# A change to a kernel

A Trainium2 kernel in raw Bass. Each change is traced through the code before it is run; then its result is given, and at the end why.

## The inputs

The reference program's inputs, by name, type and shape:

~~~text
L0_attn_x: float32 [4, 512, 128]
L0_attn_W_q: float32 [128, 128]
L0_attn_b_q: float32 [128]
L0_attn_W_k: float32 [128, 128]
L0_attn_b_k: float32 [128]
L0_attn_W_v: float32 [128, 128]
L0_attn_b_v: float32 [128]
L0_attn_W_o: float32 [128, 128]
L0_attn_b_o: float32 [128]
L0_ffn_ln1_g: float32 [128]
L0_ffn_ln1_b: float32 [128]
L0_ffn_ln2_g: float32 [128]
L0_ffn_ln2_b: float32 [128]
L0_ffn_wq: float32 [128, 128]
L0_ffn_bq: float32 [128]
L0_ffn_wk: float32 [128, 128]
L0_ffn_bk: float32 [128]
L0_ffn_wv: float32 [128, 128]
L0_ffn_bv: float32 [128]
L0_ffn_wo: float32 [128, 128]
L0_ffn_bo: float32 [128]
L0_ffn_gate_w: float32 [128, 8]
L0_ffn_gate_b: float32 [8]
L0_ffn_w1: float32 [8, 128, 512]
L0_ffn_b1: float32 [8, 512]
L0_ffn_w2: float32 [8, 512, 128]
L0_ffn_b2: float32 [8, 128]
L1_attn_w_in: float32 [384, 128]
L1_attn_b_in: float32 [384]
L1_attn_w_out: float32 [128, 128]
L1_attn_b_out: float32 [128]
L1_ffn_wi_w: float32 [512, 128]
L1_ffn_wo_w: float32 [128, 512]
L1_ffn_lora_As: float32 [8, 16, 128]
L1_ffn_lora_Bs: float32 [8, 512, 16]
L1_ffn_top_k_indices: int32 [2]
L1_ffn_top_k_values: float32 [2]
~~~

## The kernel

This version passes the check below. Parts that the changes do not touch are left out, as marked.

~~~python
from contextlib import ExitStack
import concourse.bass as bass
from concourse import mybir
F32 = mybir.dt.float32
BF16 = mybir.dt.bfloat16
I32 = mybir.dt.int32
ALU = mybir.AluOpType
ACT = mybir.ActivationFunctionType
AX = mybir.AxisListType.X
P = 128
NB, S = 4, 512
TB = S // P
H, DH = 16, 8
E, F = 8, 512
FB = F // P
TOPK = 2
RANK = 16
EPS = 1e-5
SCALE = float(1.0 / DH ** 0.5)
MASKED = -1e30
NPROD = 6
KROWS = NPROD * DH
MROWS = 3
QPART = [0, 0, 0, 1, 1, 2]
KPART = [0, 1, 2, 0, 1, 0]
UNITS = 8
LEAD = 3
NPT = 8
PLAN = {
    (0, 0): ["stats+"], (0, 1): ["norm+"], (0, 2): ["hT+"], (0, 3): ["q+"],
    (1, 1): ["m1"], (1, 2): ["k+"], (1, 3): ["v+"],
    (3, 1): ["m2"], (3, 3): ["o0"],
    (5, 1): ["m3"], (5, 3): ["o1"],
    (7, 1): ["m0+"], (7, 3): ["o2"],
}
HEADJOBS = ["stats", "norm", "hT", "q", "k", "v"]
TAIL = ["o3", "onT", "out"]
NOBANK = ("stats", "norm")
def bank_jobs():
    order = []
    for u in range(UNITS):
        for k in range(4):
            order += [j for j in PLAN.get((u, k), []) if j.rstrip("+") not in NOBANK]
    return order + TAIL
BANK = bank_jobs()
BANKHEAD = ["hT", "q", "k", "v", "m0"]
def program(nc, d):
    with ExitStack() as ctx:
        def sb(name, shape, dt=F32):
            return ctx.enter_context(nc.sbuf_tensor(name, shape, dt))
        def sem(name):
            return ctx.enter_context(nc.semaphore(name))
        ps = ctx.enter_context(nc.psum_tensor("ps", [P, 8, 512], F32))
        SH = 7
        shared = ps[:, SH, :]
        shared_t = shared.rearrange("p (i c) -> p i c", c=P)
        pv_bank = ps[:, 6, :]
        NT = TB * (NB + 1)
        x = sb("x", [P, NT, P])
# ... lines 60 to 62 left out
        mv = sb("mv", [P, TB, 2])
        rstd = sb("rstd", [P, TB])
        rstd2 = sb("rstd2", [P, TB])
        lntmp = sb("lntmp", [P, TB])
        minus_half = sb("minus_half", [P, TB])
        hT = sb("hT", [P, S])
        q32 = sb("q32", [P, 2, S])
        rem = sb("rem", [P, 2, S])
        parts = sb("parts", [P, 2, 3, S], BF16)
        qs = [sb(f"qs{i}", [P, H // 2, S], BF16) for i in range(2)]
        ks = [sb(f"ks{i}", [P, H // 2, S], BF16) for i in range(2)]
        va = [sb(f"va{i}", [P, TB, H, 32]) for i in range(2)]
        negm = sb("negm", [P, 2, 2, 2, TB])
        mrem = sb("mrem", [P, 2, 2, TB])
        mpart = sb("mpart", [P, 2, 3, 2 * TB], BF16)
        mrow = sb("mrow", [2 * 3 * 2 * TB, P], BF16)
        pt = sb("pt", [P, NPT, 1024])
        ot = sb("ot", [P, S])
        rc = sb("rc", [P, TB, 4])
# ... lines 82 to 96 left out
        bvb = sb("bvb", [P, 3, P])
        bob = sb("bob", [P, 3, P])
        gcol = sb("gcol", [P, 4])
        w1 = sb("w1", [P, E, F])
        w2 = sb("w2", [P, E, FB, P])
        b1c = sb("b1c", [P, E, FB])
        b2r = sb("b2r", [E, P])
        gw = sb("gw", [P, E])
        gbb = sb("gbb", [P, E])
        hTa = sb("hTa", [P, NB, S])
        logit = sb("logit", [P, TB, E])
        lmax = sb("lmax", [P, TB])
        pref_i = sb("pref_i", [P, TB, E], I32)
        pref = sb("pref", [P, TB, E])
        score = sb("score", [P, TB, E])
        smax = sb("smax", [P, TB])
        oneh = sb("oneh", [P, TB, E])
        ohT = sb("ohT", [E, NB, S])
        ohTb = sb("ohTb", [E, NB, S], BF16)
        pick = sb("pick", [E, E, P], BF16)
        ohs = sb("ohs", [E, S])
        relu = pt[:, 0, :].rearrange("p (a c) -> p a c", a=2)
        fold = pt[:, 1, :].rearrange("p (a c) -> p a c", a=2)
        mid = pt[:, 2:4, :].rearrange("p a (b c) -> p (a b) c", b=2)
        wi_raw = pt[:, 4, 0:F].rearrange("p (a c) -> p a c", c=P)
        wo_raw = pt[:, 4, F:2 * F]
        loA = pt[0:RANK, 5, 0:TOPK * P].rearrange("p (a c) -> p a c", a=TOPK)
        loB = pt[:, 5, F:F + TOPK * FB * RANK].rearrange("p (a b c) -> p a b c", a=TOPK, b=FB)
        loBT = pt[0:RANK, 6, :].rearrange("p (a c) -> p a c", a=TOPK)
        wiT = pt[:, 7, 0:F]
        wk = sb("wk", [P, TOPK, F])
        wo2 = sb("wo2", [P, FB, P])
        idx = sb("idx", [1, TOPK], I32)
        tkv = sb("tkv", [P, TOPK])
# ... lines 131 to 133 left out
        lora_loaded = sem("lora_loaded")
        const_done = sem("const_done")
        set_dve = sem("set_dve")
        set_pe = sem("set_pe")
# ... lines 138 to 146 left out
        qk_loaded = [sem("qk_loaded0"), sem("qk_loaded1")]
# ... lines 148 to 150 left out
        m_loaded = sem("m_loaded")
# ... lines 152 to 172 left out
        W = [
# ... lines 174 to 180 left out
        ORDER = [("attn", 0), ("moe", None), ("attn", 1), ("attn", 0), ("moe", None), ("ffn", None),
                 ("attn", 2), ("ffn", None)]
        ATTN_LN, ATTN_BANK = NB + 1, len(BANKHEAD) + NB * len(BANK)
        ATTN_HALVES, ATTN_QUADS = NB * UNITS + LEAD, NB * 4 + 1
        SETUP_BANK = 3 + 2 * TOPK
        ONE = 1
# ... lines 187 to 218 left out
        def tiles(t, b):
            return t[:, bass.ds(b * TB, TB), :] if not isinstance(b, int) else t[:, b * TB:(b + 1) * TB, :]
        def tile(t, b, j):
            return t[:, b * TB + j, :]
        def wait(eng, s, n):
            if not isinstance(n, int) or n > 0:
                eng.wait_ge(s, n)
        def apart(eng, s, n):
            wait(eng, s, n)
            if not isinstance(n, int):
                eng.sem_inc(stood_apart, 1)
        block = ctx.enter_context(nc.Block())
        def ln_stats(v, b, n, src, x_ready):
            if x_ready is not None:
                v.wait_ge(x_done, x_ready)
            wait(v, ln_x, n)
            for j in range(TB):
                v.bn_stats(stats[:, j, :], tile(src, b, j)).then_inc(ln_stat, 1)
            apart(v, ln_stat, n * 8 + 4)
            for j in range(TB):
                v.bn_aggr(mv[:, j, :], stats[:, j, :]).then_inc(ln_stat, 1)
        def ln_pool(g, n, twice):
            def step(i):
                return n * 7 + i
# ... lines 243 to 260 left out
        def ln_norm(v, b, n, bank_n, src, keep):
            v.wait_ge(ln_rstd, n * 7 + 7)
            if bank_n is not None:
                wait(v, bank_full, bank_n)
            if keep:
                for j in range(TB):
                    v.tensor_scalar(tile(res, b, j), tile(src, b, j), mv[:, j, 0:1], rstd[:, j:j + 1],
                                    ALU.subtract, ALU.mult).then_inc(h_kept, 1)
            for j in range(TB):
                ins = v.tensor_scalar(lnx[:, j, :], tile(src, b, j), mv[:, j, 0:1], rstd2[:, j:j + 1],
                                      ALU.subtract, ALU.mult)
            ins.then_inc(ln_x, 1)
        def transpose_ln(pe, n, bank_n):
            pe.wait_ge(ln_x, n + 1)
            wait(pe, bank_free, bank_n)
            for j in range(TB):
                ins = pe.transpose(shared_t[:, j, :], lnx[:, j, :], identf[:, :])
            ins.then_inc(bank_full, 1)
        def numbers(cnt, b, par):
            return dict(b=b, par=par, ln=b + cnt["ln"], half=b * UNITS + cnt["half"], quad=b * 4 + cnt["quad"],
                        unit=b * UNITS + cnt["attn"] * NB * UNITS, prep=b + cnt["prep"],
                        x_ready=b + (cnt["xd"] - NB + 1) if cnt["xd"] else None, ot=b * 4 + (cnt["attn"] * NB * 4 + ONE),
                        kept=b * TB + cnt["kept"],
                        xd=b + cnt["xd"])
        def bank_number(cnt, job, b):
            return b * len(BANK) + (cnt["bank"] + len(BANKHEAD) + BANK.index(job))
        def pass1_tile(pe, w, N, g, hf, r):
            s, i = r // TB, r % TB
            n = (N["half"] + 2 * g + hf) * 8 + r
            t, lo = 2 * g + hf, 64 * s
            q, k = qs[N["par"]], ks[N["par"]]
            width = (i + 1) * P if w["causal"] else S
            wait(pe, max_done, n - 1)
            ins = pe.matmul(ps[:, r % 2, 0:width], q[lo:lo + KROWS, t, i * P:(i + 1) * P],
                            k[lo:lo + KROWS, t, 0:width], start=True, stop=not w["causal"])
            if w["causal"]:
                ins = pe.matmul(ps[:, r % 2, i * P:width], identb[:, :], mask_q[:, :], start=False, stop=True)
            ins.then_inc(p1_ready, 1)
        def rowmax_tile(v, w, N, g, hf, r):
            s, i = r // TB, r % TB
            n = (N["half"] + 2 * g + hf) * 8 + r
            width = (i + 1) * P if w["causal"] else S
            v.wait_ge(p1_ready, n + 1)
            v.tensor_reduce(negm[:, g % 2, s, hf, i:i + 1], ps[:, r % 2, 0:width], AX, ALU.max,
                            negate=True).then_inc(max_done, 1)
        def split_max(g_, N, g, bank_n):
            n = (N["quad"] + g) * 4
            apart(g_, max_done, (N["half"] + 2 * g + 2) * 8)
            apart(g_, m_parts, n)
# ... lines 310 to 312 left out
            apart(g_, m_parts, n + 1)
            g_.tensor_tensor(rem_, src, mpart[:, :, 0, :], ALU.subtract).then_inc(m_parts, 1)
            apart(g_, m_parts, n + 2)
            g_.tensor_copy(mpart[:, :, 1, :], rem_).then_inc(m_parts, 1)
            apart(g_, m_parts, n + 3)
            g_.tensor_tensor(mpart[:, :, 2, :], rem_, mpart[:, :, 1, :], ALU.subtract).then_inc(m_parts, 1)
        def store_max(g_, N, g, bank_n):
            apart(g_, bank_free, bank_n + 1)
            for s in range(2):
                g_.dma_start(qs[N["par"]][64 * s + KROWS:64 * s + KROWS + MROWS, 2 * g:2 * g + 2, :],
                             mrow[24 * s:24 * s + 24, :]).then_inc(m_loaded, 16)
        def slot_cols(w, hf, kb):
            q0 = kb * P if w["causal"] else 0
            if w["causal"]:
                at = {0: 0, 1: S, 2: 0, 3: S - 2 * P}[kb]
            else:
                at = (kb % 2) * S
            return at, at + S - q0, q0
        def slot_width(w, hf):
            return slot_cols(w, hf, 2 * hf + 1)[1]
        def pass2_slot(pe, w, N, u, k):
            g, hf = u // 2, u % 2
            t, lo = 2 * g + k // 2, 64 * (k % 2)
            n = (N["unit"] + u) * 4 + k
            q, kk = qs[N["par"]], ks[N["par"]]
            flat = ps[:, 2 + 2 * (k % 2):4 + 2 * (k % 2), :].rearrange("p a c -> p (a c)")
            if k == 0 and hf == 0:
                pe.wait_ge(m_loaded, (N["quad"] + g + 1) * 32)
            wait(pe, exp_done, (n - 1 if u or k else n) + ONE)
            rows = KROWS + MROWS
            for kb in (2 * hf, 2 * hf + 1):
                a, z, q0 = slot_cols(w, hf, kb)
                ins = pe.matmul(flat[:, a:z], kk[lo:lo + rows, t, kb * P:(kb + 1) * P], q[lo:lo + rows, t, q0:S],
                                start=True, stop=not w["causal"])
                if w["causal"]:
                    ins = pe.matmul(flat[:, a:a + P], identb[:, :], mask_k[:, :], start=False, stop=True)
            ins.then_inc(p2_ready, 1)
        def exp_slot(a, w, N, u, k):
            n = (N["unit"] + u) * 4 + k
            flat = ps[:, 2 + 2 * (k % 2):4 + 2 * (k % 2), :].rearrange("p a c -> p (a c)")
            width = slot_width(w, u % 2)
            a.wait_ge(p2_ready, n + 1)
            if k == 0:
                wait(a, pv_done, N["unit"] + max(u - 1, 0) + ONE)
            a.activation(pt[:, (u % 2) * 4 + k, 0:width], flat[:, 0:width], ACT.Exp).then_inc(exp_done, 1)
        def pv_blocks(pe, w, N, u, second):
            g, hf = u // 2, u % 2
            kb = 2 * hf + second
            a, z, q0 = slot_cols(w, hf, kb)
            if not second:
                pe.wait_ge(exp_done, (N["unit"] + u + 1) * 4 + ONE)
                if hf == 0:
                    wait(pe, ot_ready, N["ot"] + g)
            for j in range(4):
                ins = pe.matmul(pv_bank[32 * j:32 * j + 32, q0:S], va[N["par"]][:, kb, 4 * g + j, :],
                                pt[:, hf * 4 + j, a:z], start=(kb == 0), stop=(kb == TB - 1))
            if second:
                ins.then_inc(pv_done, 1)
        def pe_job(pe, w, cnt, N, job, bn):
            if job == "hT":
                transpose_ln(pe, N["ln"], bn)
            elif job in ("q", "k"):
                wait(pe, bank_free, bn)
                pe.matmul(shared, w["wq" if job == "q" else "wk"], hT[:, :], start=True, stop=True).then_inc(bank_full, 1)
            elif job == "v":
                wait(pe, bank_free, bn)
                for i in range(TB):
                    ins = pe.matmul(shared_t[:, i, :], hT[:, i * P:(i + 1) * P], w["wv"], start=True, stop=True)
                ins.then_inc(bank_full, 1)
            elif job[0] == "m":
                g = int(job[1])
                pe.wait_ge(m_parts, (N["quad"] + g) * 4 + 4)
                apart(pe, bank_free, bn)
                pe.transpose(shared[0:48, 0:P // 2].bitcast(BF16), mpart[:, :, :, :].rearrange("p s r c -> p (s r c)"),
                             identb[:, :]).then_inc(bank_full, 1)
            elif job in ("o0", "o1", "o2", "o3"):
                pe.wait_ge(ot_ready, N["ot"] + int(job[1]) + 1)
                wait(pe, bank_free, bn)
                for i in range(TB):
                    ins = pe.transpose(shared_t[:, i, :], ot[:, i * P:(i + 1) * P], identf[:, :])
                ins.then_inc(bank_full, 1)
            elif job == "onT":
                wait(pe, bank_free, bn)
                for i in range(TB):
                    ins = pe.transpose(shared_t[:, i, :], on[:, i, :], identf[:, :])
                ins.then_inc(bank_full, 1)
            elif job == "out":
                wait(pe, bank_free, bn)
                for i in range(TB):
                    ins = pe.matmul(shared_t[:, i, :], onT[:, i * P:(i + 1) * P], w["wo"], start=True, stop=True)
                ins.then_inc(bank_full, 1)
        def act_job(a, w, cnt, N, job, bn):
# ... lines 405 to 407 left out
            elif job in ("q", "k"):
                c_ = 0 if job == "q" else 1
                col = 2 * w["n"] + c_
                a.wait_ge(bank_full, bn + 1)
                wait(a, split_done, (N["prep"] - 1) * 6 + 3 * c_ + 3)
                a.activation(q32[:, c_, :], shared, ACT.Identity, bias=bcols[:, col:col + 1],
                             scale=SCALE if job == "q" else 1.0).then_inc(bank_free, 1)
                a.wait_ge(bank_free, bn + 1)
                for hv in range(2):
                    wait(a, qk_loaded[hv], N["prep"] * (4 * NPROD * 16))
                a.activation(parts[:, c_, 0, :], q32[:, c_, :], ACT.Copy).then_inc(hi_done, 1)
            elif job[0] == "m":
                a.wait_ge(bank_full, bn + 1)
                wait(a, m_loaded, (N["quad"] + int(job[1])) * 32)
                a.activation(mrow[:, :], shared[0:48, 0:P // 2].bitcast(BF16), ACT.Copy).then_inc(bank_free, 1)
            elif job == "onT":
                a.wait_ge(bank_full, bn + 1)
                a.activation(onT[:, :], shared, ACT.Copy).then_inc(bank_free, 1)
        def ot_copy(a, N, u):
            g = u // 2
            a.wait_ge(pv_done, N["unit"] + u + 1 + ONE)
            a.activation(ot[:, :], pv_bank, ACT.Copy).then_inc(ot_ready, 1)
        def dve_job(v, w, cnt, N, job, bn):
# ... lines 431 to 434 left out
            elif job == "v":
                v.wait_ge(bank_full, bn + 1)
                v.tensor_tensor(va[N["par"]][:, :, :, 0:DH],
                                shared_t.rearrange("p i (h e) -> p i h e", e=DH),
                                bvb[:, w["n"]:w["n"] + 1, :].rearrange("p o (h e) -> p o h e", e=DH)
                                .broadcast_to([P, TB, H, DH]), ALU.add).then_inc(bank_free, 1)
            elif job in ("o0", "o1", "o2", "o3"):
                g = int(job[1])
                v.wait_ge(bank_full, bn + 1)
                o4 = shared_t.rearrange("p i (j e) -> p i j e", e=32)
                v.reciprocal(rc[:, :, :], o4[:, :, :, DH]).then_inc(rc_done, 1)
                v.wait_ge(rc_done, N["ot"] - ONE + g + 1)
                v.tensor_tensor(on[:, :, 32 * g:32 * g + 32].rearrange("p i (j e) -> p i j e", e=DH),
# ... lines 448 to 450 left out
            elif job == "out":
# ... lines 452 to 458 left out
                if w["nan_guard"]:
                    v.tensor_scalar(upd2[:, :, :], upd[:, :, :], 0.0, None, ALU.max).then_inc(guard_done, 1)
                    v.wait_ge(guard_done, N["b"] * 2 + 1)
                    v.scalar_tensor_tensor(upd[:, :, :], upd[:, :, :], 0.0, upd2[:, :, :], ALU.min,
                                           ALU.add).then_inc(guard_done, 1)
                    v.wait_ge(guard_done, N["b"] * 2 + 2)
                v.tensor_tensor(dst, dst, upd[:, :, :], ALU.add).then_inc(x_done, 1)
                v.wait_ge(x_done, N["xd"] + 1)
        def pool_job(g_, w, cnt, N, job, bn):
            if job == "norm":
                ln_pool(g_, N["ln"], w["moe"])
            elif job in ("q", "k"):
                c_ = 0 if job == "q" else 1
                n = N["prep"] * 6 + 3 * c_
                apart(g_, hi_done, N["prep"] * 2 + c_ + 1)
                g_.tensor_tensor(rem[:, c_, :], q32[:, c_, :], parts[:, c_, 0, :], ALU.subtract).then_inc(split_done, 1)
                apart(g_, split_done, n + 1)
                g_.tensor_copy(parts[:, c_, 1, :], rem[:, c_, :]).then_inc(split_done, 1)
                apart(g_, split_done, n + 2)
                g_.tensor_tensor(parts[:, c_, 2, :], rem[:, c_, :], parts[:, c_, 1, :],
# ... lines 479 to 482 left out
        def walk(eng, w, cnt, b, par, scores, job_fn, unit_end=None):
            N, M = numbers(cnt, b, par), numbers(cnt, b + 1, 1 - par)
            for u in range(UNITS):
                for k in range(4):
                    if scores:
                        scores(N, M, u, k)
                    for job in PLAN.get((u, k), []):
                        lead, name = job.endswith("+"), job.rstrip("+")
                        at = "hT+" if name in NOBANK else job
                        job_fn(eng, w, cnt, M if lead else N, name, bank_number(cnt, at, b))
                if unit_end:
                    unit_end(N, M, u)
        def head(eng, w, cnt, job_fn):
            N = numbers(cnt, 0, 0)
            for name in HEADJOBS:
                at = "hT" if name in NOBANK else name
                job_fn(eng, w, cnt, N, name, cnt["bank"] + BANKHEAD.index(at))
            return N
        def lead_of(N, M, u):
            h = u + LEAD
            return (N, h // 2, h % 2) if h < UNITS else (M, (h - UNITS) // 2, h % 2)
        def attention_pe(pe, w, cnt):
            wait(pe, y_free, cnt["y"])
            N0 = head(pe, w, cnt, pe_job)
            for h in range(LEAD):
                if h == 0:
                    pe.wait_ge(qk_loaded[0], (N0["prep"] + 1) * (4 * NPROD * 16))
                for r in range(8):
                    pass1_tile(pe, w, N0, h // 2, h % 2, r)
            pe_job(pe, w, cnt, N0, "m0", cnt["bank"] + BANKHEAD.index("m0"))
            def scores(N, M, u, k):
                pass2_slot(pe, w, N, u, k)
                L, g, hf = lead_of(N, M, u)
                if k == 0 and hf == 0 and g in (0, 2):
                    pe.wait_ge(qk_loaded[g // 2], (L["prep"] + 1) * (4 * NPROD * 16))
                for r in (2 * k, 2 * k + 1):
                    pass1_tile(pe, w, L, g, hf, r)
                if k in (1, 3) and u > 0:
                    pv_blocks(pe, w, N, u - 1, k == 3)
            with pe.Fori(0, NB // 2) as i:
                for par in range(2):
                    b = i * 2 + par
                    walk(pe, w, cnt, b, par, scores, pe_job)
                    N = numbers(cnt, b, par)
                    pv_blocks(pe, w, N, UNITS - 1, False)
                    pv_blocks(pe, w, N, UNITS - 1, True)
                    for job in TAIL:
                        pe_job(pe, w, cnt, N, job, bank_number(cnt, job, b))
        def attention_dve(v, w, cnt):
            N0 = head(v, w, cnt, dve_job)
            wait(v, m_parts, N0["quad"] * 4)
            for h in range(LEAD):
                for r in range(8):
                    rowmax_tile(v, w, N0, h // 2, h % 2, r)
            def scores(N, M, u, k):
                L, g, hf = lead_of(N, M, u)
                for r in (2 * k, 2 * k + 1):
                    if k == 0 and r == 0 and hf == 0:
                        wait(v, m_parts, (L["quad"] + g - 1) * 4)
                    rowmax_tile(v, w, L, g, hf, r)
            with v.Fori(0, NB // 2) as i:
                for par in range(2):
                    b = i * 2 + par
                    walk(v, w, cnt, b, par, scores, dve_job)
                    N = numbers(cnt, b, par)
                    for job in TAIL:
                        dve_job(v, w, cnt, N, job, bank_number(cnt, job, b))
        def attention_act(a, w, cnt):
            N0 = head(a, w, cnt, act_job)
            act_job(a, w, cnt, N0, "m0", cnt["bank"] + BANKHEAD.index("m0"))
            def scores(N, M, u, k):
                exp_slot(a, w, N, u, k)
            def unit_end(N, M, u):
                if u % 2 == 0 and u > 0:
                    ot_copy(a, N, u - 1)
            with a.Fori(0, NB // 2) as i:
                for par in range(2):
                    b = i * 2 + par
                    walk(a, w, cnt, b, par, scores, act_job, unit_end)
                    N = numbers(cnt, b, par)
                    ot_copy(a, N, UNITS - 1)
                    for job in TAIL:
                        act_job(a, w, cnt, N, job, bank_number(cnt, job, b))
        def attention_pool(g_, w, cnt):
            N0 = head(g_, w, cnt, pool_job)
            pool_job(g_, w, cnt, N0, "m0", cnt["bank"] + BANKHEAD.index("m0"))
            with g_.Fori(0, NB // 2) as i:
                for par in range(2):
                    walk(g_, w, cnt, i * 2 + par, par, None, pool_job)
        def stack(sp, N, par):
            for hv in range(2):
                for c_, dst, which in ((0, qs, QPART), (1, ks, KPART)):
                    sp.wait_ge(split_done, N * 6 + 3 * c_ + 3)
                    for s in range(2):
                        lo = 64 * s + 32 * hv
                        for p_ in range(NPROD):
                            r0 = 64 * s + DH * p_
                            sp.dma_start(dst[par][r0:r0 + DH, 4 * hv:4 * hv + 4, :],
                                         parts[lo:lo + 32, c_, which[p_], :]).then_inc(qk_loaded[hv], 16)
        def attention_sync(sp, cnt):
            stack(sp, cnt["prep"], 0)
            with sp.Fori(0, NB // 2) as i:
                for par in range(2):
                    stack(sp, i * 2 + par + 1 + cnt["prep"], 1 - par)
        def moe_pe(pe, cnt):
            def one_batch(b):
                bn = b * 3 + cnt["bank"]
                transpose_ln(pe, b + cnt["ln"], bn)
                pe.wait_ge(bank_free, bn + 1)
                for i in range(TB):
                    ins = pe.matmul(shared_t[:, i, 0:E], hT[:, i * P:(i + 1) * P], gw[:, :], start=True, stop=True)
                ins.then_inc(bank_full, 1)
                pe.wait_ge(route, (b + cnt["moe"] * NB) * 6 + 6)
                for i in range(TB):
                    ins = pe.transpose(shared_t[0:E, i, :], oneh[:, i, :], identf[:, :])
                ins.then_inc(bank_full, 1)
            with pe.Fori(0, NB) as b:
                one_batch(b)
            pe.wait_ge(max_done, (cnt["half"]) * 8)
            pe.wait_ge(bank_free, cnt["bank"] + 3 * NB)
            pe.wait_ge(hta_done, (cnt["moe"] + 1) * NB + ONE)
            with pe.Fori(0, NB) as b:
                n0 = b * (E * FB) + cnt["up"]
                m0 = b * (E * FB) + cnt["mid"]
                pe.wait_ge(ohs_done, b + (cnt["moe"] * NB + 1))
                wait(pe, y_free, b + cnt["y"])
                for i in range(TB):
                    pe.matmul(ps[:, 6, i * P:(i + 1) * P], ohs[:, i * P:(i + 1) * P], b2r[:, :],
                              start=(i == 0), stop=False, skip_group_check=True)
                def down(n):
                    e, fb = n // FB, n % FB
                    pe.wait_ge(mid_done, m0 + n + 1)
                    for i in range(TB):
                        ins = pe.matmul(ps[:, 6, i * P:(i + 1) * P], mid[:, n % 4, i * P:(i + 1) * P],
                                        w2[:, e, fb, :], start=False, stop=(n == E * FB - 1), skip_group_check=True)
                    ins.then_inc(down_done, 1)
                for n in range(E * FB):
                    e, fb = n // FB, n % FB
                    if fb == 0:
                        apart(pe, mid_done, m0 + max(n - FB, 0))
                        pe.matmul(ps[:, 4 + e % 2, :], pick[:, e, :], ohTb[:, b, :], start=True,
                                  stop=True).then_inc(mask_ready, 1)
                    if n >= 4:
                        pe.wait_ge(relu_done, b * (E * FB) + (cnt["relu"] + n - 3))
                    pe.matmul(ps[:, n % 4, :], w1[:, e, fb * P:(fb + 1) * P], hTa[:, b, :], start=True,
                              stop=True).then_inc(up_ready, 1)
                    if n >= 2:
                        down(n - 2)
                down(E * FB - 2)
                down(E * FB - 1)
        def moe_act(a, cnt):
            with a.Fori(0, NB) as b:
# ... lines 635 to 638 left out
                a.wait_ge(bank_full, bn + 3)
                a.activation(ohT[:, b, :], shared[0:E, :], ACT.Copy).then_inc(ohT_done, 1)
                a.activation(ohTb[:, b, :], shared[0:E, :], ACT.Copy).then_inc(bank_free, 1)
            with a.Fori(0, NB) as b:
                for n in range(E * FB):
                    e, fb = n // FB, n % FB
                    a.wait_ge(up_ready, b * (E * FB) + (cnt["up"] + n + 1))
                    wait(a, mid_done, b * (E * FB) + (cnt["mid"] + max(n - 1, 0)))
                    a.activation(relu[:, n % 2, :], ps[:, n % 4, :], ACT.Relu, bias=b1c[:, e, fb:fb + 1])\
                        .then_inc(relu_done, 1)
        def moe_dve(v, cnt):
            with v.Fori(0, NB) as b:
# ... lines 651 to 658 left out
                v.wait_ge(bank_free, bn + 2)
                v.tensor_reduce(lmax[:, :], logit[:, :, :], AX, ALU.max).then_inc(route, 1)
                def spread(t):
                    return t[:, :].rearrange("p (i o) -> p i o", o=1).broadcast_to([P, TB, E])
# ... lines 663 to 666 left out
                v.wait_ge(route, r + 3)
                v.tensor_reduce(smax[:, :], score[:, :, :], AX, ALU.max).then_inc(route, 1)
                v.wait_ge(route, r + 4)
                v.tensor_tensor(oneh[:, :, :], score[:, :, :], spread(smax), ALU.is_equal).then_inc(route, 2)
                v.scalar_tensor_tensor(tiles(x, b), tiles(res, b), 0.5, tiles(x, b), ALU.mult,
                                       ALU.add).then_inc(half_done, 1)
            with v.Fori(0, NB) as b:
                for n in range(E * FB):
# ... lines 675 to 677 left out
                    v.wait_ge(relu_done, b * (E * FB) + (cnt["relu"] + n + 1))
                    wait(v, down_done, b * (E * FB) + (cnt["mid"] + max(n - 3, 0)))
                    v.tensor_tensor(mid[:, n % 4, :], relu[:, n % 2, :], ps[:, 4 + e % 2, :],
                                    ALU.mult).then_inc(mid_done, 1)
# ... lines 682 to 687 left out
        def moe_pool(g_, cnt):
            with g_.Fori(0, NB) as b:
                ln_pool(g_, b + cnt["ln"], False)
                apart(g_, bank_free, b * 3 + (cnt["bank"] + 1))
                g_.tensor_copy(hTa[:, b, :], hT[:, :]).then_inc(hta_done, 1)
            with g_.Fori(0, NB) as b:
                apart(g_, ohT_done, b + (cnt["moe"] * NB + 1))
                apart(g_, down_done, b * (E * FB) + cnt["mid"])
                g_.tensor_copy(ohs[:, :], ohT[:, b, :]).then_inc(ohs_done, 1)
        def ffn_pe(pe, cnt):
            with pe.Fori(0, NB) as b:
# ... lines 699 to 701 left out
            with pe.Fori(0, NB) as b:
                m0 = b * FB + cnt["mid"]
                wait(pe, y_free, b + cnt["y"])
                def down(n):
                    pe.wait_ge(mid_done, m0 + n + 1)
                    for i in range(TB):
                        ins = pe.matmul(ps[:, 6, i * P:(i + 1) * P], mid[:, n, i * P:(i + 1) * P], wo2[:, n, :],
                                        start=(n == 0 and i == 0), stop=(n == FB - 1), skip_group_check=True)
                    ins.then_inc(down_done, 1)
                for n in range(FB):
                    for kx in range(TOPK):
                        if kx == 0:
                            wait(pe, relu_done, b * FB + (cnt["relu"] + max(n - 1, 0)))
                        else:
                            wait(pe, fold_done, b * FB + (cnt["fold"] + max(n - 1, 0)))
                        pe.matmul(ps[:, (2 * n + kx) % 4, :], wk[:, kx, n * P:(n + 1) * P], hTa[:, b, :], start=True,
                                  stop=True).then_inc(up_ready, 1)
                    if n >= 1:
                        down(n - 1)
                down(FB - 1)
        def ffn_act(a, cnt):
            with a.Fori(0, NB) as b:
                a.wait_ge(bank_full, b + (cnt["bank"] + 1))
                a.activation(hTa[:, b, :], shared, ACT.Copy).then_inc(bank_free, 1)
            with a.Fori(0, NB) as b:
                for n in range(FB):
                    a.wait_ge(up_ready, b * (FB * TOPK) + (cnt["up"] + 2 * n + 1))
                    wait(a, mid_done, b * FB + (cnt["mid"] + max(n - 1, 0)))
                    a.activation(relu[:, n % 2, :], ps[:, (2 * n) % 4, :], ACT.Relu).then_inc(relu_done, 1)
        def ffn_dve(v, cnt):
            with v.Fori(0, NB) as b:
                ln_stats(v, b, b + cnt["ln"], x, b + (cnt["xd"] - NB + 1))
                ln_norm(v, b, b + cnt["ln"], b + cnt["bank"], x, False)
            with v.Fori(0, NB) as b:
                for n in range(FB):
                    v.wait_ge(up_ready, b * (FB * TOPK) + (cnt["up"] + 2 * n + 2))
                    wait(v, mid_done, b * FB + (cnt["mid"] + max(n - 1, 0)))
                    v.tensor_scalar(fold[:, n % 2, :], ps[:, (2 * n + 1) % 4, :], 0.0, tkv[:, 1:2], ALU.max,
                                    ALU.mult).then_inc(fold_done, 1)
                    v.wait_ge(fold_done, b * FB + (cnt["fold"] + n + 1))
                    v.wait_ge(relu_done, b * FB + (cnt["relu"] + n + 1))
                    wait(v, down_done, b * FB + (cnt["mid"] + max(n - 3, 0)))
                    v.scalar_tensor_tensor(mid[:, n, :], relu[:, n % 2, :], tkv[:, 0:1], fold[:, n % 2, :], ALU.mult,
                                           ALU.add).then_inc(mid_done, 1)
# ... lines 746 to 750 left out
        def ffn_pool(g_, cnt):
            with g_.Fori(0, NB) as b:
                ln_pool(g_, b + cnt["ln"], False)
# ... lines 754 to 761 left out
        for c_, v_ in enumerate((d["L0_ffn_bq"], d["L0_ffn_bk"], d["L0_attn_b_q"], d["L0_attn_b_k"], b_in[0:P],
                                 b_in[P:2 * P])):
            o = v_.rearrange("(h t s e) -> s h e t", h=2, s=2, e=DH)
            for s in range(2):
                for hv in range(2):
                    wl.append((bcol[64 * s + 32 * hv:64 * s + 32 * hv + 32, c_:c_ + 1], o[s, hv]))
        for j, v_ in enumerate((d["L0_ffn_bv"], d["L0_attn_b_v"], b_in[2 * P:3 * P])):
            wl.append((bvb[:, j, :], v_.partition_broadcast(P)))
# ... lines 770 to 775 left out
            (w2[:, :, :, :].rearrange("p e a h -> p (e a) h"), d["L0_ffn_w2"].rearrange("e (a p) h -> p (e a) h", p=P)),
            (b1c[:, :, :].rearrange("p e a -> p (e a)"), d["L0_ffn_b1"].rearrange("e (a p) -> p (e a)", p=P)),
            (b2r[:, :], d["L0_ffn_b2"]),
            (gw[:, :], d["L0_ffn_gate_w"]),
            (gbb[:, :], d["L0_ffn_gate_b"].partition_broadcast(P)),
            (wi_raw[:, :, :], d["L1_ffn_wi_w"].rearrange("(a p) h -> p a h", p=P)),
            (wo_raw[:, :], d["L1_ffn_wo_w"]),
            (tkv[:, :], d["L1_ffn_top_k_values"].partition_broadcast(P)),
        ]
        NCONST = 23
        @block.sync
        def _(sp):
            sp.dma_start(*loads[0]).then_inc(x_loaded, 16)
            sp.dma_start(idx[:, :], d["L1_ffn_top_k_indices"].rearrange("(o k) -> o k", o=1)).then_inc(idx_loaded, 16)
            for dst, src in wl:
                sp.dma_start(dst, src, allow_slow_non_contiguous=True).then_inc(w_loaded, 16)
            sp.wait_ge(idx_loaded, 16)
            for kx in range(TOPK):
                which = sp.value_load(idx[0:1, kx:kx + 1], min_val=0, max_val=E - 1)
                sp.dma_start(loA[:, kx, :], d["L1_ffn_lora_As"][bass.ds(which, 1), :, :]
                             .rearrange("o r h -> (o r) h")).then_inc(lora_loaded, 16)
                sp.dma_start(loB[:, kx, :, :], d["L1_ffn_lora_Bs"][bass.ds(which, 1), :, :]
                             .rearrange("o (a p) r -> p (o a) r", p=P)).then_inc(lora_loaded, 16)
            sp.wait_ge(const_done, NCONST)
            for kind, w, cnt in phases:
                if kind == "attn":
                    attention_sync(sp, cnt)
            last = phases[-1][2]
            out_t = d["out"].rearrange("b (i p) h -> b p i h", p=P)
            for b in range(NB):
                sp.wait_ge(x_done, last["xd"] + b + 1)
                sp.dma_start(out_t[b], tiles(x, b)).then_inc(out_done, 16)
            sp.wait_ge(out_done, 16 * NB)
            for hv in range(2):
                sp.wait_ge(qk_loaded[hv], c["prep"] * (4 * NPROD * 16))
        @block.gpsimd
        def _(g_):
            done = [0]
            for s in credited:
                g_.sem_inc(s, ONE)
            def const(ins):
                done[0] += 1
                ins.then_inc(const_done, 1)
            const(g_.memset(identf[:, :], 0.0))
            const(g_.memset(identb[:, :], 0.0))
            const(g_.memset(mask_q[:, :], 0.0))
            const(g_.memset(mask_k[:, :], 0.0))
            const(g_.memset(pick[:, :, :], 0.0))
            for i in range(2):
                const(g_.memset(va[i][:, :, :, :], 0.0))
                const(g_.memset(ks[i][:, :, :], 1.0))
            g_.wait_ge(const_done, 9)
            const(g_.affine_select(out=identf[:, :], in_=identf[:, :], compare_op=ALU.not_equal, fill=1.0, base=0,
                                   pattern=[[-1, P]], channel_multiplier=1))
            const(g_.affine_select(out=identb[:, :], in_=identb[:, :], compare_op=ALU.not_equal, fill=1.0, base=0,
                                   pattern=[[-1, P]], channel_multiplier=1))
            const(g_.affine_select(out=mask_q[:, :], in_=mask_q[:, :], compare_op=ALU.is_ge, fill=MASKED, base=0,
                                   pattern=[[-1, P]], channel_multiplier=1))
            const(g_.affine_select(out=mask_k[:, :], in_=mask_k[:, :], compare_op=ALU.is_ge, fill=MASKED, base=0,
                                   pattern=[[1, P]], channel_multiplier=-1))
            const(g_.affine_select(out=pick[:, :, :], in_=pick[:, :, :], compare_op=ALU.not_equal, fill=1.0, base=0,
                                   pattern=[[-1, E], [0, P]], channel_multiplier=1))
            for i in range(2):
                const(g_.memset(va[i][:, :, :, DH:DH + 1], 1.0))
            const(g_.memset(minus_half[:, :], -0.5))
            const(g_.memset(x[:, TB * NB:NT, :], 0.0))
            const(g_.memset(ones_col[:, :], 1.0))
            const(g_.memset(zero_col[:, :], 0.0))
            const(g_.iota(pref_i[:, :, :], pattern=[[0, TB], [-1, E]], base=E, channel_multiplier=0))
            g_.wait_ge(const_done, 21)
            const(g_.tensor_copy(pref[:, :, :], pref_i[:, :, :]))
            g_.wait_ge(const_done, 22)
            const(g_.memset(upd2[:, 0, 0:1], 0.0))
            assert done[0] == NCONST
            g_.wait_ge(const_done, NCONST)
            for kind, w, cnt in phases:
                if kind == "attn":
                    attention_pool(g_, W[w], cnt)
                elif kind == "moe":
                    moe_pool(g_, cnt)
                else:
                    ffn_pool(g_, cnt)
            apart(g_, m_loaded, c["quad"] * 32)
        @block.vector
        def _(v):
            v.wait_ge(const_done, NCONST)
            v.wait_ge(x_loaded, 16)
            v.wait_ge(w_loaded, 16 * len(wl))
            bn = 0
            def leave(dst, src=shared):
                nonlocal bn
                v.wait_ge(bank_full, bn + 1)
                v.tensor_copy(dst, src).then_inc(bank_free, 1)
                bn += 1
            leave(wT[:, :, :].rearrange("p a c -> p (a c)"))
            v.wait_ge(bank_free, 1)
            v.tensor_copy(bcols[:, :], bcol[:, :]).then_inc(set_dve, 1)
            v.wait_ge(set_dve, 1)
            v.tensor_scalar(bcols[:, 0:6:2], bcol[:, 0:6:2], SCALE, None, ALU.mult).then_inc(set_dve, 1)
            for j, src in enumerate((wraw[:, 0, :], wraw[:, 1, :], wraw[:, 4, :], wraw[:, 5, :], wT[:, 0, :],
                                     wT[:, 1, :])):
                o = src.rearrange("p (h t s e) -> p s h e t", h=2, s=2, e=DH)
                for s in range(2):
                    for hv in range(2):
                        v.tensor_copy(wperm[:, j, 64 * s + 32 * hv:64 * s + 32 * hv + 32]
                                      .rearrange("p (e t) -> p e t", e=DH), o[:, s, hv]).then_inc(set_dve, 1)
            leave(wiT[:, :])
            leave(wo2[:, :, :].rearrange("p a c -> p (a c)"))
            for kx in range(TOPK):
                leave(loBT[:, kx, :], shared[0:RANK, :])
            for kx in range(TOPK):
                v.wait_ge(bank_full, bn + 1)
                v.tensor_tensor(wk[:, kx, :], shared, wiT[:, :], ALU.add).then_inc(bank_free, 1)
                bn += 1
            assert bn == SETUP_BANK
            for kind, w, cnt in phases:
                if kind == "attn":
                    attention_dve(v, W[w], cnt)
                elif kind == "moe":
                    moe_dve(v, cnt)
                else:
                    ffn_dve(v, cnt)
        SET_DVE = 2 + 6 * 4
        @block.scalar
        def _(a):
            a.wait_ge(const_done, NCONST)
            a.wait_ge(w_loaded, 16 * len(wl))
            a.wait_ge(set_dve, SET_DVE)
            for kind, w, cnt in phases:
                if kind == "attn":
                    attention_act(a, W[w], cnt)
                elif kind == "moe":
                    moe_act(a, cnt)
                else:
                    ffn_act(a, cnt)
        @block.tensor
        def _(pe):
            pe.wait_ge(const_done, NCONST)
            pe.wait_ge(w_loaded, 16 * len(wl))
            bn = 0
            def flip(pairs):
                nonlocal bn
                wait(pe, bank_free, bn)
                for dst, src in pairs:
                    ins = pe.transpose(dst, src, identf[:, :])
                ins.then_inc(bank_full, 1)
                bn += 1
            flip([(shared_t[:, i, :], wraw[:, 8 + i, :]) for i in range(4)])
            flip([(shared_t[:, i, :], wi_raw[:, i, :]) for i in range(FB)])
            flip([(shared_t[:, i, :], wo_raw[:, i * P:(i + 1) * P]) for i in range(FB)])
            pe.wait_ge(lora_loaded, 16 * 2 * TOPK)
            for kx in range(TOPK):
                flip([(shared_t[0:RANK, i, :], loB[:, kx, i, :]) for i in range(FB)])
            for kx in range(TOPK):
                wait(pe, bank_free, bn)
                pe.matmul(shared, loA[:, kx, :], loBT[:, kx, :], start=True, stop=True).then_inc(bank_full, 1)
                bn += 1
            pe.wait_ge(set_dve, SET_DVE)
            for kind, w, cnt in phases:
                if kind == "attn":
                    attention_pe(pe, W[w], cnt)
                elif kind == "moe":
                    moe_pe(pe, cnt)
                else:
                    ffn_pe(pe, cnt)
NAMES = ["L0_attn_x", "L0_attn_W_q", "L0_attn_b_q", "L0_attn_W_k", "L0_attn_b_k", "L0_attn_W_v", "L0_attn_b_v",
# ... lines 942 to 946 left out
def kernel(**inputs):
# ... lines 948 to 952 left out
    for name in NAMES:
        a = np.ascontiguousarray(inputs[name])
        arrays[f"in_{name}"] = a
        d[name] = nc.dram_tensor(f"in_{name}", a.shape, mybir.dt.from_np(a.dtype), kind="ExternalInput").ap()
    shape = inputs["L0_attn_x"].shape
    d["out"] = nc.dram_tensor("out_dram", shape, F32, kind="ExternalOutput").ap()
# ... lines 959 to 961 left out
~~~

## The check

Each version is built for the chip and then run in the instruction-level simulator with its race detector on. The run must end, and the outputs must be finite and agree with the reference within bounds. A version can fail by a data race, a semaphore race, a deadlock, NaN or inf, wrong values, a read of memory that it has not written, or a refusal by the build. The simulator fills memory that was never written with NaN and refuses most reads of bytes that still belong to an earlier tile.

## Change 1, to the kernel above

~~~diff
--- before.py
+++ after.py
@@ -25,6 +25,7 @@
 KPART = [0, 1, 2, 0, 1, 0]
 UNITS = 8
 LEAD = 3
+STACKED = (2 * 2 * NPROD + 2) * 16
 NPT = 8
 PLAN = {
     (0, 0): ["stats+"], (0, 1): ["norm+"], (0, 2): ["hT+"], (0, 3): ["q+"],
@@ -69,7 +70,7 @@
         q32 = sb("q32", [P, 2, S])
         rem = sb("rem", [P, 2, S])
         parts = sb("parts", [P, 2, 3, S], BF16)
-        qs = [sb(f"qs{i}", [P, H // 2, S], BF16) for i in range(2)]
+        qs = [sb(f"qs{i}", [P, 2, H // 2, S], BF16) for i in range(2)]
         ks = [sb(f"ks{i}", [P, H // 2, S], BF16) for i in range(2)]
         va = [sb(f"va{i}", [P, TB, H, 32]) for i in range(2)]
         negm = sb("negm", [P, 2, 2, 2, TB])
@@ -103,7 +104,6 @@
         b2r = sb("b2r", [E, P])
         gw = sb("gw", [P, E])
         gbb = sb("gbb", [P, E])
-        hTa = sb("hTa", [P, NB, S])
         logit = sb("logit", [P, TB, E])
         lmax = sb("lmax", [P, TB])
         pref_i = sb("pref_i", [P, TB, E], I32)
@@ -111,13 +111,15 @@
         score = sb("score", [P, TB, E])
         smax = sb("smax", [P, TB])
         oneh = sb("oneh", [P, TB, E])
-        ohT = sb("ohT", [E, NB, S])
-        ohTb = sb("ohTb", [E, NB, S], BF16)
+        mzero = sb("mzero", [MROWS, 4, S], BF16)
         pick = sb("pick", [E, E, P], BF16)
         ohs = sb("ohs", [E, S])
         relu = pt[:, 0, :].rearrange("p (a c) -> p a c", a=2)
         fold = pt[:, 1, :].rearrange("p (a c) -> p a c", a=2)
         mid = pt[:, 2:4, :].rearrange("p a (b c) -> p (a b) c", b=2)
+        hTa = pt[:, 4:6, :].rearrange("p a (b c) -> p (a b) c", b=2)
+        ohT = pt[0:E, 6:8, :].rearrange("p a (b c) -> p (a b) c", b=2)
+        ohTb = pt[0:E, 1, :].bitcast(BF16).rearrange("p (a c) -> p a c", a=NB)
         wi_raw = pt[:, 4, 0:F].rearrange("p (a c) -> p a c", c=P)
         wo_raw = pt[:, 4, F:2 * F]
         loA = pt[0:RANK, 5, 0:TOPK * P].rearrange("p (a c) -> p a c", a=TOPK)
@@ -287,12 +289,12 @@
         def pass1_tile(pe, w, N, g, hf, r):
             s, i = r // TB, r % TB
             n = (N["half"] + 2 * g + hf) * 8 + r
-            t, lo = 2 * g + hf, 64 * s
+            t = 2 * g + hf
             q, k = qs[N["par"]], ks[N["par"]]
             width = (i + 1) * P if w["causal"] else S
             wait(pe, max_done, n - 1)
-            ins = pe.matmul(ps[:, r % 2, 0:width], q[lo:lo + KROWS, t, i * P:(i + 1) * P],
-                            k[lo:lo + KROWS, t, 0:width], start=True, stop=not w["causal"])
+            ins = pe.matmul(ps[:, r % 2, 0:width], q[:, s, t, i * P:(i + 1) * P], k[:, t, 0:width], start=True,
+                            stop=not w["causal"])
             if w["causal"]:
                 ins = pe.matmul(ps[:, r % 2, i * P:width], identb[:, :], mask_q[:, :], start=False, stop=True)
             ins.then_inc(p1_ready, 1)
@@ -319,7 +321,7 @@
         def store_max(g_, N, g, bank_n):
             apart(g_, bank_free, bank_n + 1)
             for s in range(2):
-                g_.dma_start(qs[N["par"]][64 * s + KROWS:64 * s + KROWS + MROWS, 2 * g:2 * g + 2, :],
+                g_.dma_start(qs[N["par"]][64 * s + KROWS:64 * s + KROWS + MROWS, s, 2 * g:2 * g + 2, :],
                              mrow[24 * s:24 * s + 24, :]).then_inc(m_loaded, 16)
         def slot_cols(w, hf, kb):
             q0 = kb * P if w["causal"] else 0
@@ -332,17 +334,16 @@
             return slot_cols(w, hf, 2 * hf + 1)[1]
         def pass2_slot(pe, w, N, u, k):
             g, hf = u // 2, u % 2
-            t, lo = 2 * g + k // 2, 64 * (k % 2)
+            t, s = 2 * g + k // 2, k % 2
             n = (N["unit"] + u) * 4 + k
             q, kk = qs[N["par"]], ks[N["par"]]
             flat = ps[:, 2 + 2 * (k % 2):4 + 2 * (k % 2), :].rearrange("p a c -> p (a c)")
             if k == 0 and hf == 0:
                 pe.wait_ge(m_loaded, (N["quad"] + g + 1) * 32)
             wait(pe, exp_done, (n - 1 if u or k else n) + ONE)
-            rows = KROWS + MROWS
             for kb in (2 * hf, 2 * hf + 1):
                 a, z, q0 = slot_cols(w, hf, kb)
-                ins = pe.matmul(flat[:, a:z], kk[lo:lo + rows, t, kb * P:(kb + 1) * P], q[lo:lo + rows, t, q0:S],
+                ins = pe.matmul(flat[:, a:z], kk[:, t, kb * P:(kb + 1) * P], q[:, s, t, q0:S],
                                 start=True, stop=not w["causal"])
                 if w["causal"]:
                     ins = pe.matmul(flat[:, a:a + P], identb[:, :], mask_k[:, :], start=False, stop=True)
@@ -414,7 +415,7 @@
                              scale=SCALE if job == "q" else 1.0).then_inc(bank_free, 1)
                 a.wait_ge(bank_free, bn + 1)
                 for hv in range(2):
-                    wait(a, qk_loaded[hv], N["prep"] * (4 * NPROD * 16))
+                    wait(a, qk_loaded[hv], N["prep"] * STACKED)
                 a.activation(parts[:, c_, 0, :], q32[:, c_, :], ACT.Copy).then_inc(hi_done, 1)
             elif job[0] == "m":
                 a.wait_ge(bank_full, bn + 1)
@@ -506,7 +507,7 @@
             N0 = head(pe, w, cnt, pe_job)
             for h in range(LEAD):
                 if h == 0:
-                    pe.wait_ge(qk_loaded[0], (N0["prep"] + 1) * (4 * NPROD * 16))
+                    pe.wait_ge(qk_loaded[0], (N0["prep"] + 1) * STACKED)
                 for r in range(8):
                     pass1_tile(pe, w, N0, h // 2, h % 2, r)
             pe_job(pe, w, cnt, N0, "m0", cnt["bank"] + BANKHEAD.index("m0"))
@@ -514,7 +515,7 @@
                 pass2_slot(pe, w, N, u, k)
                 L, g, hf = lead_of(N, M, u)
                 if k == 0 and hf == 0 and g in (0, 2):
-                    pe.wait_ge(qk_loaded[g // 2], (L["prep"] + 1) * (4 * NPROD * 16))
+                    pe.wait_ge(qk_loaded[g // 2], (L["prep"] + 1) * STACKED)
                 for r in (2 * k, 2 * k + 1):
                     pass1_tile(pe, w, L, g, hf, r)
                 if k in (1, 3) and u > 0:
@@ -571,13 +572,17 @@
                     walk(g_, w, cnt, i * 2 + par, par, None, pool_job)
         def stack(sp, N, par):
             for hv in range(2):
-                for c_, dst, which in ((0, qs, QPART), (1, ks, KPART)):
+                for s in range(2):
+                    sp.dma_start(qs[par][64 * s + KROWS:64 * s + KROWS + MROWS, s, 4 * hv:4 * hv + 4, :],
+                                 mzero[:, :, :]).then_inc(qk_loaded[hv], 16)
+                for c_, which in ((0, QPART), (1, KPART)):
                     sp.wait_ge(split_done, N * 6 + 3 * c_ + 3)
                     for s in range(2):
                         lo = 64 * s + 32 * hv
                         for p_ in range(NPROD):
                             r0 = 64 * s + DH * p_
-                            sp.dma_start(dst[par][r0:r0 + DH, 4 * hv:4 * hv + 4, :],
+                            dst = qs[par][r0:r0 + DH, s] if c_ == 0 else ks[par][r0:r0 + DH]
+                            sp.dma_start(dst[:, 4 * hv:4 * hv + 4, :],
                                          parts[lo:lo + 32, c_, which[p_], :]).then_inc(qk_loaded[hv], 16)
         def attention_sync(sp, cnt):
             stack(sp, cnt["prep"], 0)
@@ -782,7 +787,7 @@
             (wo_raw[:, :], d["L1_ffn_wo_w"]),
             (tkv[:, :], d["L1_ffn_top_k_values"].partition_broadcast(P)),
         ]
-        NCONST = 23
+        NCONST = 26
         @block.sync
         def _(sp):
             sp.dma_start(*loads[0]).then_inc(x_loaded, 16)
@@ -807,7 +812,7 @@
                 sp.dma_start(out_t[b], tiles(x, b)).then_inc(out_done, 16)
             sp.wait_ge(out_done, 16 * NB)
             for hv in range(2):
-                sp.wait_ge(qk_loaded[hv], c["prep"] * (4 * NPROD * 16))
+                sp.wait_ge(qk_loaded[hv], c["prep"] * STACKED)
         @block.gpsimd
         def _(g_):
             done = [0]
@@ -824,7 +829,9 @@
             for i in range(2):
                 const(g_.memset(va[i][:, :, :, :], 0.0))
                 const(g_.memset(ks[i][:, :, :], 1.0))
-            g_.wait_ge(const_done, 9)
+                const(g_.memset(qs[i][:, :, :, :].rearrange("p s t c -> p (s t c)").bitcast(F32), 0.0))
+            const(g_.memset(mzero[:, :, :], 0.0))
+            g_.wait_ge(const_done, 12)
             const(g_.affine_select(out=identf[:, :], in_=identf[:, :], compare_op=ALU.not_equal, fill=1.0, base=0,
                                    pattern=[[-1, P]], channel_multiplier=1))
             const(g_.affine_select(out=identb[:, :], in_=identb[:, :], compare_op=ALU.not_equal, fill=1.0, base=0,
@@ -842,9 +849,9 @@
             const(g_.memset(ones_col[:, :], 1.0))
             const(g_.memset(zero_col[:, :], 0.0))
             const(g_.iota(pref_i[:, :, :], pattern=[[0, TB], [-1, E]], base=E, channel_multiplier=0))
-            g_.wait_ge(const_done, 21)
+            g_.wait_ge(const_done, 24)
             const(g_.tensor_copy(pref[:, :, :], pref_i[:, :, :]))
-            g_.wait_ge(const_done, 22)
+            g_.wait_ge(const_done, 25)
             const(g_.memset(upd2[:, 0, 0:1], 0.0))
             assert done[0] == NCONST
             g_.wait_ge(const_done, NCONST)
~~~

### Trace

1. The diff, in order.
- `STACKED = (2*2*6 + 2)*16` = 416, a new count for `qk_loaded`.
- `qs[i]` goes from [P,8,512] to [P,2,8,512] BF16.
- `hTa`, `ohT` and `ohTb` leave their own buffers for `pt` slots 4-5, 6-7 and 1; `mzero` [3,4,512] BF16 is new.
- `pass1_tile` and `pass2_slot` contract over all 128 partitions, from plane `s`.
- `store_max` writes plane `s`.
- Waits on `qk_loaded` in `act_job`, `attention_pe` and the sync tail use `STACKED`.
- `stack` issues two `mzero` DMAs at the start of each `hv`, before `sp.wait_ge(split_done, ...)`.
- `NCONST` is 26; constant waits become 12, 24 and 25; memsets for `qs` and `mzero` are added.

2. Space, per partition. Each `qs` was 8*512*2 = 8192 bytes and is now 16384, so two add 16384. `mzero` adds 4096. Removed are `hTa` 8192, `ohT` 8192 and `ohTb` 4096. Growth is zero, so space closes.

3. Constant counts. The first group was 5 + 2*2 = 9; it is now 5 + 2*3 + 1 = 12. The total is 23 + 3 = 26, and the late waits become 24 and 25. Every engine that goes on to use `qs` waits for `NCONST`. The FP32 view of `qs` has an even BF16 count. Closed.

4. Does the wider contraction keep the values? For s = 0, plane 0 holds Q in rows 0-47, its maxima in rows 48-50, and zeros in rows 51-127. `ks` holds K in rows 0-47 and 64-111 and ones elsewhere, all written. Zero times finite K is zero. Pass 2 adds the three maximum parts times one. Pass 1 now reads rows 48-50 as well, so they must be zero then; that is the purpose of `mzero`. Within one batch, `store_max` of group g follows `max_done` for both tiles of g, so it touches t = 2g, 2g+1 only after their pass 1. The values hold if the zero DMAs land at the right time.

5. Aliases in `pt`. `ohTb` takes 4*512*2 = 4096 bytes of slot 1, exactly one slot; `fold` uses that slot only in ffn. `relu` is slot 0 and `mid` slots 2-3, disjoint from `hTa` at 4-5 and `ohT` at 6-7. Can a late `exp` or PV read from attention meet a moe write? Batch `out` jobs come after the last `pv_blocks` on PE, and moe routing follows new `bank_full` counts from PE behind them. For the following attention, its `exp` writes need `p2_ready`, issued by PE after the moe matmuls; the last `ohT` read precedes `ohs_done`, awaited by PE. ffn after attention has the same chain through PE's transpose. The setup users `wiT`, `loA` and `loBT` finish before the phases. Nothing opens here in the printed lines; parts of moe and ffn are left out.

6. Count of `qk_loaded[0]` in one stack: 2 zero DMAs, 12 for Q and 12 for K, 26*16 = 416. That matches `STACKED` and `store_max`'s separate `m_loaded` is untouched. The total per stack is right; the question is when the next stack begins.

7. Can an increment of the next stack arrive before the wait for this one is met? Sync's first trips:
- `stack(sp, 0, 0)`, hv 0: two zero DMAs, waits `split_done` 3 and 6, issues 24 DMAs. hv 1: two zero DMAs, the same waits already met, 24 DMAs, on `qk_loaded[1]`.
- `stack(sp, 1, 1)`, hv 0: `sp.dma_start(qs[par][...], mzero[:, :, :]).then_inc(qk_loaded[hv], 16)` twice, and only then a wait for `split_done` 9.
No wait separates those two DMAs from stack 0. They add 32 to `qk_loaded[0]`, so 28 DMAs can be outstanding, 448 in all.

8. The consumers. PE's head does `pe.wait_ge(qk_loaded[0], (0+1)*416)`. With two of batch 0's DMAs still flying and the two batch-1 zero DMAs landed, the value is 416. The Trainium skill's DMA page says completion is not FIFO for an issuing engine, and that two DMAs in flight sharing a semaphore can let a wait pass on the later one's increments. So different increments can meet this wait. The activation's wait `N["prep"] * STACKED` = 416 for batch 1 has the same hole and guards overwriting `parts`.

9. Did the earlier order close this? Before, the first DMA of stack 1 stood behind `split_done` 9-type waits. Those come from Pool after `hi_done`, which comes from the activation after `qk_loaded[hv]` reached the whole of stack 0. Every increment of stack 1 followed all of stack 0. That closure remains for the 24 data DMAs, and for hv 1's zeros, which follow `split_done` for K of batch 1, but not for hv 0's zero DMAs.

10. Is the destination free when the zero DMA runs? Middle trip: `stack(sp, 2, 0)` zeros `qs[0]` rows 48-50, t 0-3, plane 0 (and 112-114, plane 1). Sync's last wait was `split_done` 12, K of batch 1, produced by PLAN (1,2) of batch 0. Batch 0's pass 2 units 2 and 3 still read t = 2, 3 of `qs[0]`, including the maxima. Nothing orders them; the maxima can be zeroed under the read, and `m1`'s store by Pool also has no order against the zero DMA. This is a real data race, later in the run than step 8. The previous Q data writes waited for batch 2's Q job, which PE issues after all of batch 0's pass 2.

11. Last trip and phase change: stack 4's zero DMAs go to `qs[0]` with the same lack of a wait, and a following attention phase's first stack does so too. The final sync wait, `c["prep"] * STACKED`, is the complete sum and is exact.

12. Weighing. No cycle appears, the totals match, and no build rule is broken by the new operands. Two faults share one cause, the ungated hv 0 zero DMAs. The unordered increments on `qk_loaded[0]` stand at the very first stack, around PE's wait for 416; the overwrite of the maxima needs batch 2's stack, during batch 0's later units. The semaphore race is expected to be met first, with the data race close behind as the alternative report.

Verdict before the run: it fails with a semaphore race (chance of passing: 4 in 100).

### Result

The version failed with a semaphore race.

~~~text
SemaphoreRace: SP (I-208) increments semaphore 116:qk_loaded0 from 416 to 432 and is not ordered after PE (I-10485)'s wait for it >= 416, which can be met by SP (I-147) (incremented it to 16), SP (I-148) (incremented it to 32), SP (I-150) (incremented it to 48), SP (I-151) (incremented it to 64), SP (I-152) (incremented it to 80), SP (I-153) (incremented it to 96), SP (I-154) (incremented it to 112), SP (I-155) (incremented it to 128), SP (I-156) (incremented it to 144), SP (I-157) (incremented it to 160), SP (I-158) (incremented it to 176), SP (I-159) (incremented it to 192), SP (I-160) (incremented it to 208), SP (I-161) (incremented it to 224), SP (I-163) (incremented it to 240), SP (I-164) (incremented it to 256), SP (I-165) (incremented it to 272), SP (I-166) (incremented it to 288), SP (I-167) (incremented it to 304), SP (I-168) (incremented it to 320), SP (I-169) (incremented it t
~~~

## Trying a fix

Step 7 found it: I-208 is an ungated zero DMA of stack 1, I-10485 PE's wait for 416; the message is cut. The zeros need the `split_done` wait for Q. The same slip across phases: the surplus `m0+` store into `qs[0]` needs a `m_loaded` wait.

~~~diff
--- before.py
+++ after.py
@@ -573,10 +573,10 @@
         def stack(sp, N, par):
             for hv in range(2):
-                for s in range(2):
-                    sp.dma_start(qs[par][64 * s + KROWS:64 * s + KROWS + MROWS, s, 4 * hv:4 * hv + 4, :],
-                                 mzero[:, :, :]).then_inc(qk_loaded[hv], 16)
                 for c_, which in ((0, QPART), (1, KPART)):
                     sp.wait_ge(split_done, N * 6 + 3 * c_ + 3)
                     for s in range(2):
+                        if c_ == 0:
+                            sp.dma_start(qs[par][64 * s + KROWS:64 * s + KROWS + MROWS, s, 4 * hv:4 * hv + 4, :],
+                                         mzero[:, :, :]).then_inc(qk_loaded[hv], 16)
                         lo = 64 * s + 32 * hv
                         for p_ in range(NPROD):
@@ -586,4 +586,5 @@
                                          parts[lo:lo + 32, c_, which[p_], :]).then_inc(qk_loaded[hv], 16)
         def attention_sync(sp, cnt):
+            wait(sp, m_loaded, cnt["quad"] * 32)
             stack(sp, cnt["prep"], 0)
             with sp.Fori(0, NB // 2) as i:
~~~

Q's `split_done` follows the activation's wait for the whole previous stack and PE's last pass 2 on that buffer, so both reported and hidden hazards within a phase close; the count stays 416. The `m_loaded` wait orders the surplus maxima store before the next phase's zeros, and later stores follow the activation's own `m_loaded` wait. No space is added and no cycle is visible. The remaining risk is the new aliases in left-out moe and ffn lines. Chance of passing: 82 in 100.

The patched version passed the check.

The run confirms that the patched version has neither a reported race nor a deadlock; it was not run on a chip. The patch cures the fault and keeps the change. It gives up the zeros' early start. `wait(sp, m_loaded, cnt["quad"] * 32)` also holds the phase's first Q and K DMAs, which write other rows. To free them, the zeros and this wait could come after those DMAs: sync takes its instructions in order, and a zero DMA is now the first DMA of a stack. No run tested such an order. No run tested that line alone. The forecast's remaining risk was a guess at left-out lines.

## Why change 1 failed

The deciding rule is in the message: an increment ordered neither after the wait nor after the increments it counted may meet that wait. The Trainium skill's DMA page gives the reason: completion is not FIFO. Before the change, no stack began with a DMA ahead of its `split_done` wait. A chip could be harmed: PE could read rows of `qs` or `ks` that have not landed. Not run.

The trace in hindsight. The forecast was right. Steps 7 and 8 decided it. One claim of step 9 is too strong: it says the closure remains for the 24 data DMAs, but that closure rests on the activation's wait for 416, which has the hole named in step 8. In the failing version those DMAs still follow PE's wait, through the activation's wait for `bank_full`, but not certainly the landing of all of stack 0. Step 10's second fault, zeros written to `qs[0]` under batch 0's pass 2, follows from the code but is not shown by the runs. In the patched version stack 2's zeros wait for `split_done` 15, which comes from the Q job in batch 1's walk. Step 12's count of two faults leaves out a third hazard: the surplus `m0+` store into `qs[0]` at the end of a phase against the next phase's zeros. It too follows from the code, and no run showed it. Step 5 rested partly on left-out moe and ffn lines; the patched version keeps those aliases and passed.

To carry over. When DMAs are added to a loop that counts on a shared semaphore, check that the first one of each new round stands behind a wait implying, for each consumer's wait for the previous round, either that this wait was met or that all the increments it counts had landed. A correct total per round does not show this. Check also that the rows they write have no earlier store still in flight and no earlier read still to come, across phases as well.
